# A change to a kernel

A Trainium2 kernel in Tile for eight cores. Each change is traced through the code before it is run; then its result is given, and at the end why.

## The reference

~~~python
import numpy as np
import jax
import jax.numpy as jnp
def _softmax(x, axis=-1):
    return jax.nn.softmax(x, axis=axis)
def _gelu(x):
    return jax.nn.gelu(x, approximate=True)
def _silu(x):
    return jax.nn.silu(x)
def _sigmoid(x):
    return jax.nn.sigmoid(x)
def _layernorm(x, axis=-1, eps=1e-5):
    m = jnp.mean(x, axis=axis, keepdims=True)
    v = jnp.var(x, axis=axis, keepdims=True)
    return (x - m) / jnp.sqrt(v + eps)
def _scatter_add(tgt, idx, src, axis=0):
    return tgt.at[idx].add(src)
def _segment_sum(src, seg, n):
    return jax.ops.segment_sum(src, seg, n)
kernel_name = 'mk_conv_preact_d1_conv_nchw256_d2cb5a'
def setup_float32(seed: int = 0):
    np.random.seed(seed)
    _w = jnp.asarray
    def _rec_inputs():
        import jax
        import jax.numpy as jnp
        _gk = jax.random.key(0)
        x = -0.0003957 + 1 * jax.random.normal(jax.random.fold_in(_gk, 1), (16, 256, 56, 56), jnp.float32)
        return x
    x = _rec_inputs()
    def _L0_conv_setup():
        import jax, jax.numpy as jnp
        import numpy as np
        DIM, K, B, H, W = (256, 7, 16, 56, 56)
        EPS = 1e-05
        def _conv(x, w, pad, groups=1):
            return jax.lax.conv_general_dilated(x, w, window_strides=(1, 1), padding=[(pad, pad), (pad, pad)], dimension_numbers=('NCHW', 'OIHW', 'NCHW'), feature_group_count=groups)
        def _bn(x, g, b, m, v):
            scale = g / jnp.sqrt(v + EPS)
            bias = b - m * scale
            return x * scale[None, :, None, None] + bias[None, :, None, None]
        def _silu(x):
            return x * jax.nn.sigmoid(x)
        key = jax.random.key(0)
        ks = jax.random.split(key, 12)
        f = lambda k_, shp, s=0.05: jax.random.normal(k_, shp, jnp.float32) * s
        d = {'x': jax.random.normal(ks[0], (B, DIM, H, W), jnp.float32), 'w3': f(ks[1], (DIM, DIM, 3, 3)), 'g1': 1.0 + f(ks[2], (DIM,)), 'b1': f(ks[3], (DIM,)), 'm1': f(ks[4], (DIM,)), 'v1': jax.random.uniform(ks[4], (DIM,), jnp.float32) + 0.5, 'w1': f(ks[5], (DIM, DIM, 1, 1)), 'g2': 1.0 + f(ks[6], (DIM,)), 'b2': f(ks[7], (DIM,)), 'm2': f(ks[8], (DIM,)), 'v2': jax.random.uniform(ks[8], (DIM,), jnp.float32) + 0.5, 'dw7': f(ks[9], (DIM, 1, 7, 7)), 'dwk': f(ks[10], (DIM, 1, K, K)), 'g3': 1.0 + f(ks[11], (DIM,)), 'b3': f(ks[11], (DIM,)), 'm3': f(ks[11], (DIM,)), 'v3': jax.random.uniform(ks[11], (DIM,), jnp.float32) + 0.5}
        return d
    _L0_conv_all = _L0_conv_setup()
    _L0_conv_in = {k: v for k, v in _L0_conv_all.items() if k in ('w3', 'g1', 'b1', 'm1', 'v1', 'w1', 'g2', 'b2', 'm2', 'v2', 'dw7', 'dwk', 'g3', 'b3', 'm3', 'v3', )}
    del _L0_conv_all
    return {
        "x": x,
        "L0_conv_w3": _L0_conv_in["w3"],
        "L0_conv_g1": _L0_conv_in["g1"],
        "L0_conv_b1": _L0_conv_in["b1"],
        "L0_conv_m1": _L0_conv_in["m1"],
        "L0_conv_v1": _L0_conv_in["v1"],
        "L0_conv_w1": _L0_conv_in["w1"],
        "L0_conv_g2": _L0_conv_in["g2"],
        "L0_conv_b2": _L0_conv_in["b2"],
        "L0_conv_m2": _L0_conv_in["m2"],
        "L0_conv_v2": _L0_conv_in["v2"],
        "L0_conv_dw7": _L0_conv_in["dw7"],
        "L0_conv_dwk": _L0_conv_in["dwk"],
        "L0_conv_g3": _L0_conv_in["g3"],
        "L0_conv_b3": _L0_conv_in["b3"],
        "L0_conv_m3": _L0_conv_in["m3"],
        "L0_conv_v3": _L0_conv_in["v3"],
    }
def reference_float32(x, L0_conv_w3, L0_conv_g1, L0_conv_b1, L0_conv_m1, L0_conv_v1, L0_conv_w1, L0_conv_g2, L0_conv_b2, L0_conv_m2, L0_conv_v2, L0_conv_dw7, L0_conv_dwk, L0_conv_g3, L0_conv_b3, L0_conv_m3, L0_conv_v3):
    import jax
    import jax.numpy as jnp
    def _L0_conv_ref(x, w3, g1, b1, m1, v1, w1, g2, b2, m2, v2, dw7, dwk, g3, b3, m3, v3):
        import jax, jax.numpy as jnp
        import numpy as np
        DIM, K, B, H, W = (256, 7, 16, 56, 56)
        EPS = 1e-05
        def _conv(x, w, pad, groups=1):
            return jax.lax.conv_general_dilated(x, w, window_strides=(1, 1), padding=[(pad, pad), (pad, pad)], dimension_numbers=('NCHW', 'OIHW', 'NCHW'), feature_group_count=groups)
        def _bn(x, g, b, m, v):
            scale = g / jnp.sqrt(v + EPS)
            bias = b - m * scale
            return x * scale[None, :, None, None] + bias[None, :, None, None]
        def _silu(x):
            return x * jax.nn.sigmoid(x)
        rep = _silu(_bn(_conv(x, w3, 1), g1, b1, m1, v1) + _bn(_conv(x, w1, 0), g2, b2, m2, v2))
        y = rep + _conv(x, dw7, 3, groups=DIM) + _conv(x, dwk, K // 2, groups=DIM)
        return _silu(_bn(y, g3, b3, m3, v3))
    def _gn(v, G=32, eps=1e-5):
        B_, C_, H_, W_ = v.shape
        g = v.reshape(B_, G, C_ // G, H_, W_)
        m = jnp.mean(g, axis=(2, 3, 4), keepdims=True)
        s = jnp.var(g, axis=(2, 3, 4), keepdims=True)
        return ((g - m) / jnp.sqrt(s + eps)).reshape(v.shape)
    def _ln_c(v, eps=1e-6):
        m = jnp.mean(v, axis=1, keepdims=True)
        s = jnp.var(v, axis=1, keepdims=True)
        return (v - m) / jnp.sqrt(s + eps)
    def _ln_t(v, eps=1e-5):
        m = jnp.mean(v, axis=-1, keepdims=True)
        s = jnp.var(v, axis=-1, keepdims=True)
        return (v - m) / jnp.sqrt(s + eps)
    def _to_tokens(v):
        B_, C_, H_, W_ = v.shape
        return v.reshape(B_, C_, H_ * W_).transpose(0, 2, 1)
    def _from_tokens(t, like):
        B_, C_, H_, W_ = like.shape
        return t.transpose(0, 2, 1).reshape(B_, C_, H_, W_)
    x = x + _L0_conv_ref(_gn(x), L0_conv_w3, L0_conv_g1, L0_conv_b1, L0_conv_m1, L0_conv_v1, L0_conv_w1, L0_conv_g2, L0_conv_b2, L0_conv_m2, L0_conv_v2, L0_conv_dw7, L0_conv_dwk, L0_conv_g3, L0_conv_b3, L0_conv_m3, L0_conv_v3)
    return x
_drawn_inputs = setup_float32
def setup_float32(seed=0):
    import zlib
    import numpy as np
    out = dict(_drawn_inputs(seed))
    spreads = {}
    factors = {'L0_conv_b1': 3.752,
     'L0_conv_m1': 3.216,
     'L0_conv_g2': 3.666,
     'L0_conv_b2': 3.26,
     'L0_conv_m2': 3.269,
     'L0_conv_b3': 3.17,
     'L0_conv_m3': 3.018}
    for name, (base, spread) in spreads.items():
        noise = np.random.default_rng([zlib.crc32(name.encode()), seed]).standard_normal(out[name].shape)
        drawn = base * np.exp(spread * noise) if base else spread * noise
        out[name] = jnp.asarray(drawn.astype(out[name].dtype))
    for name, factor in factors.items():
        out[name] = (out[name] * factor).astype(out[name].dtype)
    return out
def setup_inputs():
    return {k: jnp.asarray(v).astype(jnp.bfloat16) for k, v in setup_float32(0).items()}
def reference(**inputs):
    out = reference_float32(**{k: v.astype(jnp.float32) for k, v in inputs.items()})
    return jax.tree.map(lambda v: v.astype(jnp.bfloat16), out)
~~~

## The kernel

This version passes the check below.

~~~python
import concourse.tile as tile
from concourse import mybir, bass
from concourse.libnrt import PhysicalAddress
from concourse.masks import make_identity
from concourse.replica_groups import get_dma_mask_from_physical, logical_to_physical_core_id
BF = mybir.dt.bfloat16
F32 = mybir.dt.float32
ET = mybir.EngineType
AF = mybir.ActivationFunctionType
ALU = mybir.AluOpType
HW = 3136
W = 56
RPC = 8
CH = RPC * W
NCH = 7
PW = 62
PR = 63
BR = 60
PAR = ["g1", "b1", "m1", "v1", "g2", "b2", "m2", "v2", "g3", "b3", "m3", "v3"]
def input_shard_spec():
    return {"x": (("core_a", "core_b", "hbm"), None, None, None)}
def arm_route(arm):
    rank = arm.logical % 8
    lead = (arm.logical - rank) % 128
    pd = logical_to_physical_core_id(lead, arm.node_id_4, trn_type="TRN2")
    return rank, PhysicalAddress.from_phys(pd), get_dma_mask_from_physical(arm.pa.phys, pd)
def kernel(tc, ins, outs):
    nc = tc.nc
    out = outs[0]
    x = ins["x"]
    p_ = {k[len("L0_conv_"):]: v for k, v in ins.items() if k.startswith("L0_conv_")}
    outv = out.rearrange("n c h w -> n c (h w)")
    xv = x.rearrange("n (b p) h w -> p n b (h w)", p=128)
    units = [(i, b) for i in range(2) for b in range(2)]
    NP = len(units) * NCH
    gat = [nc.dram_tensor(f"gat{k}", [8, 128, CH], BF, kind="Internal") for k in range(NP)]
    with tc.sbuf_pool(name="const", bufs=1) as cp, \
            tc.sbuf_pool(name="big", bufs=1) as bp, \
            tc.sbuf_pool(name="rep", bufs=2) as rp, \
            tc.sbuf_pool(name="bsets", bufs=2) as bs, \
            tc.sbuf_pool(name="work", bufs=4) as wp, \
            tc.psum_pool(name="psd", bufs=3) as psd, \
            tc.psum_pool(name="psw", bufs=3) as psw, \
            tc.psum_pool(name="pst", bufs=2) as pst:
        xt = {}
        for i, b in units:
            xt[i, b] = bp.tile([128, HW], BF, name=f"xt{i}{b}")
        w3r, w1r = [], []
        for i, b in units[:2]:
            nc.sync.dma_start(out=xt[i, b][:], in_=xv[:, i, b, :])
        for m in range(2):
            t = bp.tile([128, 2304], BF, name=f"w3r{m}")
            nc.scalar.dma_start(out=t[:], in_=p_["w3"][m * 128:(m + 1) * 128].rearrange("o i kh kw -> o (i kh kw)"))
            w3r.append(t)
            t = bp.tile([128, 256], BF, name=f"w1r{m}")
            nc.scalar.dma_start(out=t[:], in_=p_["w1"][m * 128:(m + 1) * 128].rearrange("o i kh kw -> o (i kh kw)"))
            w1r.append(t)
        par = cp.tile([128, 12, 2], BF, name="par")
        for n, k in enumerate(PAR):
            nc.gpsimd.dma_start(out=par[:, n, :], in_=p_[k].rearrange("(b p) -> p b", p=128))
        ka = cp.tile([128, 8, 56], BF, name="ka")
        kb_ = cp.tile([128, 8, 56], BF, name="kb")
        nc.vector.memset(ka[:], 0.0)
        nc.vector.memset(kb_[:], 0.0)
        for r in range(4):
            for t, k in ((ka, "dw7"), (kb_, "dwk")):
                src = p_[k].rearrange("(s c) o kh kw -> c s (o kh kw)", c=32)
                nc.sync.dma_start(out=t[32 * r:32 * r + 32, :, 0:49 - 7 * r], in_=src[:, :, 7 * r:49])
        for i, b in units[2:]:
            nc.sync.dma_start(out=xt[i, b][:], in_=xv[:, i, b, :])
        ident = cp.tile([128, 128], BF, name="ident")
        make_identity(nc, ident[:])
        G = cp.tile([128, 128], F32, name="G")
        nc.gpsimd.memset(G[:], 0.125)
        g3d = G[:].rearrange("p (a c) -> p a c", c=8)
        nc.gpsimd.affine_select(out=g3d, in_=g3d, compare_op=ALU.is_ge, fill=0.0, base=0,
                                pattern=[[-8, 16], [0, 8]], channel_multiplier=1)
        nc.gpsimd.affine_select(out=g3d, in_=g3d, compare_op=ALU.is_ge, fill=0.0, base=7,
                                pattern=[[8, 16], [0, 8]], channel_multiplier=-1)
        mh = cp.tile([128, 8], F32, name="mh")
        nc.gpsimd.memset(mh[:], -0.5)
        mask32 = cp.tile([128, 32], BF, name="mask32")
        nc.vector.tensor_add(out=mask32[:], in0=ident[:, 0:32], in1=ident[:, 32:64])
        nc.vector.tensor_add(out=mask32[:], in0=mask32[:], in1=ident[:, 64:96])
        nc.vector.tensor_add(out=mask32[:], in0=mask32[:], in1=ident[:, 96:128])
        pf = cp.tile([128, 12, 2], F32, name="pf")
        nc.vector.tensor_copy(out=pf[:], in_=par[:])
        p4 = pf[:].rearrange("p (n q) b -> p n q b", q=4)
        ve = cp.tile([128, 3, 2], F32, name="ve")
        nc.vector.tensor_scalar(out=ve[:], in0=p4[:, :, 3, :], scalar1=1e-5, scalar2=None, op0=ALU.add)
        rs = cp.tile([128, 3, 2], F32, name="rs")
        nc.gpsimd.tensor_tensor(out=rs[:], in0=ve[:], in1=mh[:, 0:6].rearrange("p (a b) -> p a b", b=2), op=ALU.pow)
        sc = cp.tile([128, 3, 2], F32, name="sc")
        nc.vector.tensor_mul(out=sc[:], in0=rs[:], in1=p4[:, :, 0, :])
        bi = cp.tile([128, 3, 2], F32, name="bi")
        nc.vector.tensor_mul(out=bi[:], in0=sc[:], in1=p4[:, :, 2, :])
        nc.vector.tensor_sub(out=bi[:], in0=p4[:, :, 1, :], in1=bi[:])
        b12 = cp.tile([128, 2], F32, name="b12")
        nc.vector.tensor_add(out=b12[:], in0=bi[:, 0, :], in1=bi[:, 1, :])
        xn = {}
        for i, b in units:
            xn[i, b] = bp.tile([128, PR, PW], BF, name=f"xn{i}{b}")
            t = xn[i, b]
            nc.gpsimd.memset(t[:, 0:3, :], 0.0)
            nc.gpsimd.memset(t[:, 59:PR, :], 0.0)
            nc.gpsimd.memset(t[:, 3:59, 0:3], 0.0)
            nc.gpsimd.memset(t[:, 3:59, 59:62], 0.0)
        def norm(i, b):
            st = wp.tile([128, 7, 6], F32, name="st")
            for c in range(7):
                nc.vector.bn_stats(out=st[:, c, :], in_=xt[i, b][:, c * CH:(c + 1) * CH])
            mv = wp.tile([128, 2], F32, name="mv")
            nc.vector.bn_aggr(out=mv[:], in_=st[:])
            ex = wp.tile([128, 2], F32, name="ex")
            nc.vector.tensor_copy(out=ex[:, 0:1], in_=mv[:, 0:1])
            nc.vector.scalar_tensor_tensor(out=ex[:, 1:2], in0=mv[:, 0:1], scalar=mv[:, 0:1], in1=mv[:, 1:2],
                                           op0=ALU.mult, op1=ALU.add)
            ps = pst.tile([128, 512], F32, name="tp")
            nc.tensor.matmul(ps[:, 0:2], lhsT=G[:], rhs=ex[:], start=True, stop=True)
            gm = wp.tile([128, 2], F32, name="gm")
            nc.vector.tensor_copy(out=gm[:], in_=ps[:, 0:2])
            vg = wp.tile([128, 1], F32, name="vg")
            nc.vector.tensor_mul(out=vg[:], in0=gm[:, 0:1], in1=gm[:, 0:1])
            nc.vector.tensor_scalar(out=vg[:], in0=vg[:], scalar1=gm[:, 1:2], scalar2=-1.0, op0=ALU.subtract, op1=ALU.mult)
            nc.vector.tensor_scalar(out=vg[:], in0=vg[:], scalar1=0.0, scalar2=1e-5, op0=ALU.max, op1=ALU.add)
            rstd = wp.tile([128, 1], F32, name="rstd")
            nc.gpsimd.tensor_tensor(out=rstd[:], in0=vg[:], in1=mh[:, 0:1], op=ALU.pow)
            nc.vector.tensor_scalar(out=xn[i, b][:, 3:59, 3:59],
                                    in0=xt[i, b][:].rearrange("p (h w) -> p h w", w=W),
                                    scalar1=gm[:, 0:1], scalar2=rstd[:], op0=ALU.subtract, op1=ALU.mult)
        wT = cp.tile([128, 2, 2, 9, 128], BF, name="wT")
        def dense_weights(m):
            ws = bp.tile([128, 2304], BF, name=f"ws{m}")
            nc.vector.tensor_scalar(out=ws[:], in0=w3r[m][:], scalar1=sc[:, 0, m:m + 1], scalar2=None, op0=ALU.mult)
            t1 = wp.tile([128, 256], F32, name="t1")
            nc.vector.tensor_scalar(out=t1[:], in0=w1r[m][:], scalar1=sc[:, 1, m:m + 1], scalar2=None, op0=ALU.mult)
            v3 = w3r[m][:].rearrange("p (i t) -> p i t", t=9)
            s3 = ws[:].rearrange("p (i t) -> p i t", t=9)
            nc.vector.scalar_tensor_tensor(out=s3[:, :, 4], in0=v3[:, :, 4], scalar=sc[:, 0, m:m + 1], in1=t1[:],
                                           op0=ALU.mult, op1=ALU.add)
            for kb in range(2):
                for t0 in range(0, 9, 5):
                    n = min(5, 9 - t0)
                    ps = pst.tile([128, 1024], BF, name="tp")
                    for t in range(n):
                        nc.tensor.transpose(ps[:, t * 128:(t + 1) * 128], s3[:, kb * 128:(kb + 1) * 128, t0 + t], ident[:])
                    nc.scalar.copy(out=wT[:, kb, m, t0:t0 + n, :].rearrange("p t o -> p (t o)"), in_=ps[:, 0:n * 128])
        kw = cp.tile([128, 8, 56], BF, name="kw")
        wD = cp.tile([128, 16, 7, 32], BF, name="wD")
        def dw_weights():
            nc.gpsimd.tensor_add(out=kw[:], in0=ka[:], in1=kb_[:])
            src = kw[:].rearrange("p s (g t) -> p (s g) t", g=2)[:, :, 0:7]
            nc.vector.tensor_mul(out=wD[:], in0=src.unsqueeze(3).to_broadcast([128, 16, 7, 32]),
                                 in1=mask32[:].unsqueeze(1).unsqueeze(1).to_broadcast([128, 16, 7, 32]))
        norm(0, 0)
        dense_weights(0)
        norm(0, 1)
        dense_weights(1)
        dw_weights()
        norm(1, 0)
        norm(1, 1)
        sets = {}
        def make_sets(i, b):
            t = bs.tile([128, 4, BR, PW], BF, name="bset")
            for r in range(4):
                for j in range(4):
                    n = min(BR, PR - r)
                    nc.sync.dma_start(out=t[32 * r:32 * r + 32, j, 0:n, :], in_=xn[i, b][32 * j:32 * j + 32, r:r + n, :])
            sets[i, b] = t
        groups = [list(range(8))]
        with tc.collective(replica_groups=groups, shared_outs=[g[:] for g in gat], sems=NP) as cc:
            for u, (i, b) in enumerate(units):
                make_sets(i, b)
                rep = rp.tile([128, HW], BF, name="rep")
                for c in range(NCH):
                    ps = psd.tile([128, CH], F32, name="psd")
                    n = 0
                    for kb in range(2):
                        for kh in range(3):
                            for kw_ in range(3):
                                nc.tensor.matmul(ps[:], lhsT=wT[:, kb, b, kh * 3 + kw_, :],
                                                 rhs=xn[i, kb][:, c * RPC + 2 + kh:c * RPC + 2 + kh + RPC, 2 + kw_:2 + kw_ + W],
                                                 start=n == 0, stop=n == 17)
                                n += 1
                    nc.scalar.activation(out=rep[:, c * CH:(c + 1) * CH], in_=ps[:], func=AF.Silu, bias=b12[:, b:b + 1], scale=1.0)
                bt = sets[i, b]
                for c in range(NCH):
                    ps = psw.tile([128, CH], F32, name="psw")
                    for p in range(14):
                        g, d = divmod(p, 7)
                        for j in range(4):
                            nc.tensor.matmul(ps[32 * j:32 * j + 32, :], lhsT=wD[:, (b * 4 + j) * 2 + g, d, :],
                                             rhs=bt[:, j, c * RPC + 4 * g:c * RPC + 4 * g + RPC, d:d + W],
                                             start=p == 0, stop=p == 13, tile_position=(0, 32 * j))
                    cs = slice(c * CH, (c + 1) * CH)
                    t = wp.tile([128, CH], F32, name="t")
                    nc.vector.tensor_add(out=t[:], in0=ps[:], in1=rep[:, cs])
                    y = wp.tile([128, CH], BF, name="y")
                    nc.scalar.activation(out=y[:], in_=t[:], func=AF.Silu, bias=bi[:, 2, b:b + 1], scale=sc[:, 2, b:b + 1])
                    nc.vector.tensor_add(out=xt[i, b][:, cs], in0=xt[i, b][:, cs], in1=y[:])
                for arm in tc.SwitchCoreId([ET.Pool], n=256):
                    rank, tpa, mask = arm_route(arm)
                    if rank == 0 and u == 0:
                        cc.wait_entry_barrier(synchronizes=[g[:] for g in gat])
                    for c in range(NCH):
                        k = u * NCH + c
                        if rank == 0:
                            cc.wait_inc(cc.sems[k], 3 * 16 + 4 * 8, acquire=[gat[k][:]])
                        else:
                            cc.remote_dma(gat[k][rank], xt[i, b][:, c * CH:(c + 1) * CH], remote_sem=cc.sems[k],
                                          pid=tpa.pnc, routing_id=tpa.rid, dma_engine_mask=mask)
                for arm in tc.SwitchCoreId([ET.SP], n=256):
                    if arm.logical % 8 == 0:
                        for c in range(NCH):
                            cs = slice(c * CH, (c + 1) * CH)
                            bsl = slice(b * 128, (b + 1) * 128)
                            nc.sync.dma_start(out=outv[i, bsl, cs], in_=xt[i, b][:, cs])
                            nc.sync.dma_start(out=outv[2 + i:16:2, bsl, cs], in_=gat[u * NCH + c][1:8])
~~~

## The check

Each version is built for the chip and then run in the instruction-level simulator with its race detector on. The run must end, and the outputs must be finite and agree with the reference within bounds. A version can fail by a data race, a semaphore race, a deadlock, NaN or inf, wrong values, a read of memory that it has not written, or a refusal by the build. The simulator fills memory that was never written with NaN and refuses most reads of bytes that still belong to an earlier tile. Tile gives a tile its slot at its first write; tiles of one tag take their slots in the order in which the code first writes them, while other ready work may be reordered; a deadlock over slots is found when the kernel is built.

## Change 1, to the kernel above

~~~diff
--- before.py
+++ after.py
@@ -5,18 +5,18 @@
 from concourse.replica_groups import get_dma_mask_from_physical, logical_to_physical_core_id
 BF = mybir.dt.bfloat16
 F32 = mybir.dt.float32
+HF = mybir.dt.float16
 ET = mybir.EngineType
 AF = mybir.ActivationFunctionType
 ALU = mybir.AluOpType
 HW = 3136
 W = 56
-RPC = 8
-CH = RPC * W
-NCH = 7
 PW = 62
-PR = 63
-BR = 60
+NB = 7
+BW = NB * W
+CHUNKS = [(0, 2), (2, 2), (4, 2), (6, 1)]
 PAR = ["g1", "b1", "m1", "v1", "g2", "b2", "m2", "v2", "g3", "b3", "m3", "v3"]
+GI = [[3, -2, -2, 2, 2, 0], [0, -2, 2, 4, -4, 0], [0, -2, -2, 8, 8, 12]]
 def input_shard_spec():
     return {"x": (("core_a", "core_b", "hbm"), None, None, None)}
 def arm_route(arm):
@@ -32,44 +32,45 @@
     outv = out.rearrange("n c h w -> n c (h w)")
     xv = x.rearrange("n (b p) h w -> p n b (h w)", p=128)
     units = [(i, b) for i in range(2) for b in range(2)]
-    NP = len(units) * NCH
-    gat = [nc.dram_tensor(f"gat{k}", [8, 128, CH], BF, kind="Internal") for k in range(NP)]
+    NC = len(CHUNKS)
+    NP = len(units) * NC
+    gat = [nc.dram_tensor(f"gat{k}", [8, 128, CHUNKS[k % NC][1] * 8 * W], BF, kind="Internal") for k in range(NP)]
+    Z = nc.dram_tensor("ztab", [256, 147], BF, kind="Internal")
     with tc.sbuf_pool(name="const", bufs=1) as cp, \
-            tc.sbuf_pool(name="big", bufs=1) as bp, \
-            tc.sbuf_pool(name="rep", bufs=2) as rp, \
-            tc.sbuf_pool(name="bsets", bufs=2) as bs, \
-            tc.sbuf_pool(name="work", bufs=4) as wp, \
-            tc.psum_pool(name="psd", bufs=3) as psd, \
-            tc.psum_pool(name="psw", bufs=3) as psw, \
-            tc.psum_pool(name="pst", bufs=2) as pst:
-        xt = {}
-        for i, b in units:
-            xt[i, b] = bp.tile([128, HW], BF, name=f"xt{i}{b}")
-        w3r, w1r = [], []
-        for i, b in units[:2]:
-            nc.sync.dma_start(out=xt[i, b][:], in_=xv[:, i, b, :])
+            tc.sbuf_pool(name="stacks", bufs=2) as sp, \
+            tc.sbuf_pool(name="small", bufs=4) as wp, \
+            tc.sbuf_pool(name="evp", bufs=3) as ep, \
+            tc.psum_pool(name="psd", bufs=2) as psd, \
+            tc.psum_pool(name="psw", bufs=2) as psw:
+        xt = {u: cp.tile([128, HW], BF, name=f"xt{u[0]}{u[1]}") for u in units}
+        xn = cp.tile([128, 14, NB, PW], BF, name="xn")
+        V = [cp.tile([128, 6, 58, 14], HF, name=f"V{b}") for b in range(2)]
+        wU = cp.tile([128, 2, 2, 3, 6, 128], HF, name="wU")
+        wD = cp.tile([112, 32, 8, 56], BF, name="wD")
+        dpl = [cp.tile([128, 6, 28, 14], HF, name=f"dpl{h}") for h in range(2)]
+        d4 = cp.tile([128, 3, 392], HF, name="d4")
+        tt = cp.tile([128, 6, 392], HF, name="tt")
+        par = cp.tile([128, 12, 2], BF, name="par")
+        kn = cp.tile([128, 2, 2, 49], BF, name="kn")
+        kz = cp.tile([128, 2, 147], BF, name="kz")
+        setup = tc.sbuf_pool(name="setup", bufs=1)
+        su = setup.__enter__()
+        w3r = [su.tile([128, 2304], BF, name=f"w3r{m}") for m in range(2)]
+        w1r = [su.tile([128, 256], BF, name=f"w1r{m}") for m in range(2)]
+        ws = [su.tile([128, 2304], HF, name=f"ws{m}") for m in range(2)]
+        ident = su.tile([128, 128], BF, name="ident")
+        idn = su.tile([128, 3, 6, 128], HF, name="idn")
+        half = HW // 2
+        nc.sync.dma_start(out=xt[0, 0][:, 0:half], in_=xv[:, 0, 0, 0:half])
+        nc.scalar.dma_start(out=xt[0, 0][:, half:HW], in_=xv[:, 0, 0, half:HW])
+        for n, k in enumerate(("dw7", "dwk")):
+            nc.scalar.dma_start(out=kn[:, n], in_=p_[k].rearrange("(b p) o kh kw -> p b (o kh kw)", p=128))
+        for n, k in enumerate(PAR):
+            (nc.sync if n % 2 else nc.scalar).dma_start(out=par[:, n, :], in_=p_[k].rearrange("(b p) -> p b", p=128))
+        nc.sync.dma_start(out=xt[0, 1][:], in_=xv[:, 0, 1, :])
         for m in range(2):
-            t = bp.tile([128, 2304], BF, name=f"w3r{m}")
-            nc.scalar.dma_start(out=t[:], in_=p_["w3"][m * 128:(m + 1) * 128].rearrange("o i kh kw -> o (i kh kw)"))
-            w3r.append(t)
-            t = bp.tile([128, 256], BF, name=f"w1r{m}")
-            nc.scalar.dma_start(out=t[:], in_=p_["w1"][m * 128:(m + 1) * 128].rearrange("o i kh kw -> o (i kh kw)"))
-            w1r.append(t)
-        par = cp.tile([128, 12, 2], BF, name="par")
-        for n, k in enumerate(PAR):
-            nc.gpsimd.dma_start(out=par[:, n, :], in_=p_[k].rearrange("(b p) -> p b", p=128))
-        ka = cp.tile([128, 8, 56], BF, name="ka")
-        kb_ = cp.tile([128, 8, 56], BF, name="kb")
-        nc.vector.memset(ka[:], 0.0)
-        nc.vector.memset(kb_[:], 0.0)
-        for r in range(4):
-            for t, k in ((ka, "dw7"), (kb_, "dwk")):
-                src = p_[k].rearrange("(s c) o kh kw -> c s (o kh kw)", c=32)
-                nc.sync.dma_start(out=t[32 * r:32 * r + 32, :, 0:49 - 7 * r], in_=src[:, :, 7 * r:49])
-        for i, b in units[2:]:
-            nc.sync.dma_start(out=xt[i, b][:], in_=xv[:, i, b, :])
-        ident = cp.tile([128, 128], BF, name="ident")
-        make_identity(nc, ident[:])
+            nc.scalar.dma_start(out=w3r[m][:], in_=p_["w3"][m * 128:(m + 1) * 128].rearrange("o i kh kw -> o (i kh kw)"))
+            nc.scalar.dma_start(out=w1r[m][:], in_=p_["w1"][m * 128:(m + 1) * 128].rearrange("o i kh kw -> o (i kh kw)"))
         G = cp.tile([128, 128], F32, name="G")
         nc.gpsimd.memset(G[:], 0.125)
         g3d = G[:].rearrange("p (a c) -> p a c", c=8)
@@ -79,44 +80,34 @@
                                 pattern=[[8, 16], [0, 8]], channel_multiplier=-1)
         mh = cp.tile([128, 8], F32, name="mh")
         nc.gpsimd.memset(mh[:], -0.5)
-        mask32 = cp.tile([128, 32], BF, name="mask32")
-        nc.vector.tensor_add(out=mask32[:], in0=ident[:, 0:32], in1=ident[:, 32:64])
-        nc.vector.tensor_add(out=mask32[:], in0=mask32[:], in1=ident[:, 64:96])
-        nc.vector.tensor_add(out=mask32[:], in0=mask32[:], in1=ident[:, 96:128])
-        pf = cp.tile([128, 12, 2], F32, name="pf")
-        nc.vector.tensor_copy(out=pf[:], in_=par[:])
-        p4 = pf[:].rearrange("p (n q) b -> p n q b", q=4)
-        ve = cp.tile([128, 3, 2], F32, name="ve")
-        nc.vector.tensor_scalar(out=ve[:], in0=p4[:, :, 3, :], scalar1=1e-5, scalar2=None, op0=ALU.add)
-        rs = cp.tile([128, 3, 2], F32, name="rs")
-        nc.gpsimd.tensor_tensor(out=rs[:], in0=ve[:], in1=mh[:, 0:6].rearrange("p (a b) -> p a b", b=2), op=ALU.pow)
-        sc = cp.tile([128, 3, 2], F32, name="sc")
-        nc.vector.tensor_mul(out=sc[:], in0=rs[:], in1=p4[:, :, 0, :])
-        bi = cp.tile([128, 3, 2], F32, name="bi")
-        nc.vector.tensor_mul(out=bi[:], in0=sc[:], in1=p4[:, :, 2, :])
-        nc.vector.tensor_sub(out=bi[:], in0=p4[:, :, 1, :], in1=bi[:])
-        b12 = cp.tile([128, 2], F32, name="b12")
-        nc.vector.tensor_add(out=b12[:], in0=bi[:, 0, :], in1=bi[:, 1, :])
-        xn = {}
-        for i, b in units:
-            xn[i, b] = bp.tile([128, PR, PW], BF, name=f"xn{i}{b}")
-            t = xn[i, b]
-            nc.gpsimd.memset(t[:, 0:3, :], 0.0)
-            nc.gpsimd.memset(t[:, 59:PR, :], 0.0)
-            nc.gpsimd.memset(t[:, 3:59, 0:3], 0.0)
-            nc.gpsimd.memset(t[:, 3:59, 59:62], 0.0)
-        def norm(i, b):
+        nc.vector.memset(kz[:], 0.0)
+        nc.vector.memset(wD[:, 0:16].bitcast(F32), 0.0)
+        nc.gpsimd.memset(xn[:, :, :, 0:3], 0.0)
+        nc.gpsimd.memset(xn[:, :, :, 59:62], 0.0)
+        nc.gpsimd.memset(xn[:, 0:3, 0, :], 0.0)
+        nc.gpsimd.memset(xn[:, 11:14, 6, :], 0.0)
+        make_identity(nc, ident[:])
+        for kw_ in range(3):
+            for v in range(6):
+                nc.gpsimd.tensor_scalar(out=idn[:, kw_, v, :], in0=ident[:], scalar1=float(GI[kw_][v]), scalar2=0.0,
+                                        op0=ALU.mult, op1=ALU.add)
+        nc.gpsimd.memset(wD[:, 16:32].bitcast(F32), 0.0)
+        for b in range(2):
+            nc.gpsimd.memset(V[b][:, :, 0:1, :], 0.0)
+            nc.gpsimd.memset(V[b][:, :, 57:58, :], 0.0)
+        for h in range(2):
+            nc.gpsimd.memset(dpl[h][:, 0, :, 0:1], 0.0)
+            nc.gpsimd.memset(dpl[h][:, 5, :, 13:14], 0.0)
+        def stats(i, b):
             st = wp.tile([128, 7, 6], F32, name="st")
             for c in range(7):
-                nc.vector.bn_stats(out=st[:, c, :], in_=xt[i, b][:, c * CH:(c + 1) * CH])
+                nc.vector.bn_stats(out=st[:, c, :], in_=xt[i, b][:, c * 448:(c + 1) * 448])
             mv = wp.tile([128, 2], F32, name="mv")
             nc.vector.bn_aggr(out=mv[:], in_=st[:])
-            ex = wp.tile([128, 2], F32, name="ex")
-            nc.vector.tensor_copy(out=ex[:, 0:1], in_=mv[:, 0:1])
-            nc.vector.scalar_tensor_tensor(out=ex[:, 1:2], in0=mv[:, 0:1], scalar=mv[:, 0:1], in1=mv[:, 1:2],
+            nc.vector.scalar_tensor_tensor(out=mv[:, 1:2], in0=mv[:, 0:1], scalar=mv[:, 0:1], in1=mv[:, 1:2],
                                            op0=ALU.mult, op1=ALU.add)
-            ps = pst.tile([128, 512], F32, name="tp")
-            nc.tensor.matmul(ps[:, 0:2], lhsT=G[:], rhs=ex[:], start=True, stop=True)
+            ps = psw.tile([128, BW], F32, name="psw")
+            nc.tensor.matmul(ps[:, 0:2], lhsT=G[:], rhs=mv[:], start=True, stop=True)
             gm = wp.tile([128, 2], F32, name="gm")
             nc.vector.tensor_copy(out=gm[:], in_=ps[:, 0:2])
             vg = wp.tile([128, 1], F32, name="vg")
@@ -125,94 +116,204 @@
             nc.vector.tensor_scalar(out=vg[:], in0=vg[:], scalar1=0.0, scalar2=1e-5, op0=ALU.max, op1=ALU.add)
             rstd = wp.tile([128, 1], F32, name="rstd")
             nc.gpsimd.tensor_tensor(out=rstd[:], in0=vg[:], in1=mh[:, 0:1], op=ALU.pow)
-            nc.vector.tensor_scalar(out=xn[i, b][:, 3:59, 3:59],
-                                    in0=xt[i, b][:].rearrange("p (h w) -> p h w", w=W),
-                                    scalar1=gm[:, 0:1], scalar2=rstd[:], op0=ALU.subtract, op1=ALU.mult)
-        wT = cp.tile([128, 2, 2, 9, 128], BF, name="wT")
+            nb = wp.tile([128, 1], F32, name="nb")
+            nc.vector.tensor_scalar(out=nb[:], in0=gm[:, 0:1], scalar1=rstd[:], scalar2=-1.0, op0=ALU.mult, op1=ALU.mult)
+            return rstd[:], nb[:]
+        def stack(i, b, rstd, nb):
+            x3 = xt[i, b][:].rearrange("p (k r w) -> p r k w", k=NB, r=8)
+            for o_, i_ in ((xn[:, 3:11, :, 3:59], x3),
+                           (xn[:, 0:3, 1:7, 3:59], x3[:, 5:8, 0:6, :]),
+                           (xn[:, 11:14, 0:6, 3:59], x3[:, 0:3, 1:7, :])):
+                nc.vector.tensor_scalar(out=o_, in0=i_, scalar1=rstd, scalar2=nb, op0=ALU.mult, op1=ALU.add)
+            t = sp.tile([112, 16, NB, PW], BF, name="stk")
+            for g in range(16):
+                nc.sync.dma_start(out=t[:, g].rearrange("p k w -> p (k w)"),
+                                  in_=xn[8 * g:8 * g + 8].rearrange("p r k w -> p (r k w)"))
+            return t
+        def dw_table():
+            nc.vector.tensor_add(out=kz[:, :, 49:98], in0=kn[:, 0], in1=kn[:, 1])
+            nc.sync.dma_start(out=Z[:, :].rearrange("(b p) f -> p b f", p=128), in_=kz[:])
+        def dw_weights(b):
+            z = Z[:, :]
+            for c in range(8):
+                src = bass.AP(z.tensor, (b * 128 + c) * 147, [[7, 14], [8 * 147, 16], [1, 56]])
+                nc.sync.dma_start(out=wD[14 * c:14 * c + 14, 16 * b:16 * b + 16, c, :], in_=src)
+        pf = cp.tile([128, 12, 2], F32, name="pf")
+        ve = cp.tile([128, 3, 2], F32, name="ve")
+        rs = cp.tile([128, 3, 2], F32, name="rs")
+        sc = cp.tile([128, 3, 2], F32, name="sc")
+        bi = cp.tile([128, 3, 2], F32, name="bi")
+        b12 = cp.tile([128, 2], F32, name="b12")
+        def bn_params():
+            nc.vector.tensor_copy(out=pf[:], in_=par[:])
+            p4 = pf[:].rearrange("p (n q) b -> p n q b", q=4)
+            nc.vector.tensor_scalar(out=ve[:], in0=p4[:, :, 3, :], scalar1=1e-5, scalar2=None, op0=ALU.add)
+            nc.gpsimd.tensor_tensor(out=rs[:], in0=ve[:], in1=mh[:, 0:6].rearrange("p (a b) -> p a b", b=2), op=ALU.pow)
+            nc.vector.tensor_mul(out=sc[:], in0=rs[:], in1=p4[:, :, 0, :])
+            nc.vector.tensor_mul(out=bi[:], in0=sc[:], in1=p4[:, :, 2, :])
+            nc.vector.tensor_sub(out=bi[:], in0=p4[:, :, 1, :], in1=bi[:])
+            nc.vector.tensor_add(out=b12[:], in0=bi[:, 0, :], in1=bi[:, 1, :])
         def dense_weights(m):
-            ws = bp.tile([128, 2304], BF, name=f"ws{m}")
-            nc.vector.tensor_scalar(out=ws[:], in0=w3r[m][:], scalar1=sc[:, 0, m:m + 1], scalar2=None, op0=ALU.mult)
+            nc.vector.tensor_scalar(out=ws[m][:], in0=w3r[m][:], scalar1=sc[:, 0, m:m + 1], scalar2=None, op0=ALU.mult)
             t1 = wp.tile([128, 256], F32, name="t1")
             nc.vector.tensor_scalar(out=t1[:], in0=w1r[m][:], scalar1=sc[:, 1, m:m + 1], scalar2=None, op0=ALU.mult)
             v3 = w3r[m][:].rearrange("p (i t) -> p i t", t=9)
-            s3 = ws[:].rearrange("p (i t) -> p i t", t=9)
+            s3 = ws[m][:].rearrange("p (i t) -> p i t", t=9)
             nc.vector.scalar_tensor_tensor(out=s3[:, :, 4], in0=v3[:, :, 4], scalar=sc[:, 0, m:m + 1], in1=t1[:],
                                            op0=ALU.mult, op1=ALU.add)
             for kb in range(2):
-                for t0 in range(0, 9, 5):
-                    n = min(5, 9 - t0)
-                    ps = pst.tile([128, 1024], BF, name="tp")
-                    for t in range(n):
-                        nc.tensor.transpose(ps[:, t * 128:(t + 1) * 128], s3[:, kb * 128:(kb + 1) * 128, t0 + t], ident[:])
-                    nc.scalar.copy(out=wT[:, kb, m, t0:t0 + n, :].rearrange("p t o -> p (t o)"), in_=ps[:, 0:n * 128])
-        kw = cp.tile([128, 8, 56], BF, name="kw")
-        wD = cp.tile([128, 16, 7, 32], BF, name="wD")
-        def dw_weights():
-            nc.gpsimd.tensor_add(out=kw[:], in0=ka[:], in1=kb_[:])
-            src = kw[:].rearrange("p s (g t) -> p (s g) t", g=2)[:, :, 0:7]
-            nc.vector.tensor_mul(out=wD[:], in0=src.unsqueeze(3).to_broadcast([128, 16, 7, 32]),
-                                 in1=mask32[:].unsqueeze(1).unsqueeze(1).to_broadcast([128, 16, 7, 32]))
-        norm(0, 0)
+                for kh in range(3):
+                    ps = psd.tile([128, 3, 512], F32, name="psd")
+                    for kw_ in range(3):
+                        lt = s3[:, kb * 128:(kb + 1) * 128, kh * 3 + kw_]
+                        for h in range(2):
+                            lo = 1 if (h == 0 and kw_ > 0) else 0
+                            hi = 2 if (h == 1 and kw_ == 1) else 3
+                            nc.tensor.matmul(ps[:, h, lo * 128:hi * 128], lhsT=lt, rhs=idn[:, kw_, h * 3 + lo:h * 3 + hi, :],
+                                             start=kw_ == 0, stop=kw_ == 2)
+                    o_ = wU[:, m, kb, kh, :, :].rearrange("p (h v) o -> p h (v o)", h=2)
+                    nc.scalar.mul(out=o_, in_=ps[:, 0:2, 0:384], mul=1.0 / 12.0)
+        def planes(i, b, h, rstd, nb):
+            d = dpl[h]
+            x4 = xt[i, b][:, h * half:(h + 1) * half].rearrange("p (h t q) -> p h t q", h=28, q=4)
+            for k in range(4):
+                nc.scalar.activation(out=d[:, k + 1], in_=x4[:, :, :, k], func=AF.Identity, bias=nb, scale=rstd)
+            nc.scalar.activation(out=d[:, 0, :, 1:14], in_=x4[:, :, 0:13, 3], func=AF.Identity, bias=nb, scale=rstd)
+            nc.scalar.activation(out=d[:, 5, :, 0:13], in_=x4[:, :, 1:14, 0], func=AF.Identity, bias=nb, scale=rstd)
+            nc.vector.tensor_scalar(out=d4[:], in0=d[:, 0:3].rearrange("p k h t -> p k (h t)"), scalar1=4.0, scalar2=None, op0=ALU.mult)
+            D = [d[:, k].rearrange("p h t -> p (h t)") for k in range(6)]
+            o = [V[b][:, v, 1 + 28 * h:29 + 28 * h, :].rearrange("p h t -> p (h t)") for v in range(6)]
+            c, e2, f, g, a_, b_ = [tt[:, k] for k in range(6)]
+            sub, add = nc.vector.tensor_sub, nc.vector.tensor_add
+            sub(out=a_, in0=D[4], in1=d4[:, 2])
+            sub(out=b_, in0=D[3], in1=d4[:, 1])
+            add(out=o[1], in0=a_, in1=b_)
+            sub(out=o[2], in0=a_, in1=b_)
+            sub(out=c, in0=D[4], in1=D[2])
+            sub(out=f, in0=d4[:, 0], in1=d4[:, 2])
+            add(out=o[0], in0=f, in1=c)
+            sub(out=e2, in0=D[3], in1=D[1])
+            sub(out=g, in0=D[5], in1=D[3])
+            nc.vector.tensor_scalar(out=e2, in0=e2, scalar1=2.0, scalar2=None, op0=ALU.mult)
+            add(out=o[3], in0=c, in1=e2)
+            sub(out=o[4], in0=c, in1=e2)
+            sub(out=g, in0=g, in1=e2)
+            sub(out=o[5], in0=g, in1=e2)
+        def dw_step(b, stk, Dn, j):
+            ps = psw.tile([128, BW], F32, name="psw")
+            for d in range(7):
+                for h in range(2):
+                    g = 2 * j + h
+                    lt = wD[:, 16 * b + g].rearrange("p c (o k) -> p k (c o)", k=7)[:, d]
+                    nc.tensor.matmul(ps[64 * h:64 * h + 64, :], lhsT=lt, rhs=stk[:, g, :, d:d + W],
+                                     start=d == 0, stop=d == 6, tile_position=(0, 64 * h))
+            ev = ep.tile([128, BW], BF, name="ev")
+            nc.scalar.copy(out=ev[:], in_=ps[:])
+            nc.scalar.dma_start(out=Dn[16 * j:16 * j + 16].rearrange("p o f -> p (o f)"), in_=ev[:])
+        nrm = {}
+        nrm[0, 0] = stats(0, 0)
+        stk = {}
+        dw_table()
+        stk[0, 0] = stack(0, 0, *nrm[0, 0])
+        dw_weights(0)
+        bn_params()
         dense_weights(0)
-        norm(0, 1)
+        nrm[0, 1] = stats(0, 1)
+        stk[0, 1] = stack(0, 1, *nrm[0, 1])
+        dw_weights(1)
         dense_weights(1)
-        dw_weights()
-        norm(1, 0)
-        norm(1, 1)
-        sets = {}
-        def make_sets(i, b):
-            t = bs.tile([128, 4, BR, PW], BF, name="bset")
-            for r in range(4):
-                for j in range(4):
-                    n = min(BR, PR - r)
-                    nc.sync.dma_start(out=t[32 * r:32 * r + 32, j, 0:n, :], in_=xn[i, b][32 * j:32 * j + 32, r:r + n, :])
-            sets[i, b] = t
+        for b in range(2):
+            nc.sync.dma_start(out=xt[1, b][:], in_=xv[:, 1, b, :])
+        setup.__exit__(None, None, None)
         groups = [list(range(8))]
-        with tc.collective(replica_groups=groups, shared_outs=[g[:] for g in gat], sems=NP) as cc:
-            for u, (i, b) in enumerate(units):
-                make_sets(i, b)
-                rep = rp.tile([128, HW], BF, name="rep")
-                for c in range(NCH):
-                    ps = psd.tile([128, CH], F32, name="psd")
-                    n = 0
-                    for kb in range(2):
-                        for kh in range(3):
-                            for kw_ in range(3):
-                                nc.tensor.matmul(ps[:], lhsT=wT[:, kb, b, kh * 3 + kw_, :],
-                                                 rhs=xn[i, kb][:, c * RPC + 2 + kh:c * RPC + 2 + kh + RPC, 2 + kw_:2 + kw_ + W],
-                                                 start=n == 0, stop=n == 17)
-                                n += 1
-                    nc.scalar.activation(out=rep[:, c * CH:(c + 1) * CH], in_=ps[:], func=AF.Silu, bias=b12[:, b:b + 1], scale=1.0)
-                bt = sets[i, b]
-                for c in range(NCH):
-                    ps = psw.tile([128, CH], F32, name="psw")
-                    for p in range(14):
-                        g, d = divmod(p, 7)
-                        for j in range(4):
-                            nc.tensor.matmul(ps[32 * j:32 * j + 32, :], lhsT=wD[:, (b * 4 + j) * 2 + g, d, :],
-                                             rhs=bt[:, j, c * RPC + 4 * g:c * RPC + 4 * g + RPC, d:d + W],
-                                             start=p == 0, stop=p == 13, tile_position=(0, 32 * j))
-                    cs = slice(c * CH, (c + 1) * CH)
-                    t = wp.tile([128, CH], F32, name="t")
-                    nc.vector.tensor_add(out=t[:], in0=ps[:], in1=rep[:, cs])
-                    y = wp.tile([128, CH], BF, name="y")
-                    nc.scalar.activation(out=y[:], in_=t[:], func=AF.Silu, bias=bi[:, 2, b:b + 1], scale=sc[:, 2, b:b + 1])
-                    nc.vector.tensor_add(out=xt[i, b][:, cs], in0=xt[i, b][:, cs], in1=y[:])
+        with tc.sbuf_pool(name="late", bufs=2, reuse_waits="tile") as lp, \
+                tc.collective(replica_groups=groups, shared_outs=[g[:] for g in gat], sems=NP) as cc:
+            state = {"entered": False}
+            def dw_all(i, b, extra):
+                Dn = lp.tile([128, 8, BW], BF, name="Dn")
+                for j in range(8):
+                    dw_step(b, stk[i, b], Dn, j)
+                    if extra and j % 2 == 1:
+                        extra.pop(0)()
+                return Dn
+            def exchange(u, c0, c1):
+                i, b = units[u]
                 for arm in tc.SwitchCoreId([ET.Pool], n=256):
                     rank, tpa, mask = arm_route(arm)
-                    if rank == 0 and u == 0:
+                    if rank == 0 and not state["entered"]:
                         cc.wait_entry_barrier(synchronizes=[g[:] for g in gat])
-                    for c in range(NCH):
-                        k = u * NCH + c
+                    for c in range(c0, c1):
+                        k = u * NC + c
+                        b0, nb_ = CHUNKS[c]
+                        cs = slice(b0 * 8 * W, (b0 + nb_) * 8 * W)
                         if rank == 0:
                             cc.wait_inc(cc.sems[k], 3 * 16 + 4 * 8, acquire=[gat[k][:]])
                         else:
-                            cc.remote_dma(gat[k][rank], xt[i, b][:, c * CH:(c + 1) * CH], remote_sem=cc.sems[k],
+                            cc.remote_dma(gat[k][rank], xt[i, b][:, cs], remote_sem=cc.sems[k],
                                           pid=tpa.pnc, routing_id=tpa.rid, dma_engine_mask=mask)
+                state["entered"] = True
                 for arm in tc.SwitchCoreId([ET.SP], n=256):
                     if arm.logical % 8 == 0:
-                        for c in range(NCH):
-                            cs = slice(c * CH, (c + 1) * CH)
+                        for c in range(c0, c1):
+                            b0, nb_ = CHUNKS[c]
+                            cs = slice(b0 * 8 * W, (b0 + nb_) * 8 * W)
                             bsl = slice(b * 128, (b + 1) * 128)
                             nc.sync.dma_start(out=outv[i, bsl, cs], in_=xt[i, b][:, cs])
-                            nc.sync.dma_start(out=outv[2 + i:16:2, bsl, cs], in_=gat[u * NCH + c][1:8])
+                            nc.sync.dma_start(out=outv[2 + i:16:2, bsl, cs], in_=gat[u * NC + c][1:8])
+            def dense(u, Dn, extra):
+                i, b = units[u]
+                for c, (b0, nb_) in enumerate(CHUNKS):
+                    R = nb_ * 8
+                    N = R * 14
+                    ps = psd.tile([128, 3, 512], F32, name="psd")
+                    for v in range(6):
+                        for n in range(6):
+                            kb, kh = divmod(n, 3)
+                            nc.tensor.matmul(ps[:, v // 2, (v % 2) * N:(v % 2) * N + N], lhsT=wU[:, b, kb, kh, v, :],
+                                             rhs=V[kb][:, v, b0 * 8 + kh:b0 * 8 + kh + R, :],
+                                             start=n == 0, stop=n == 5)
+                    mt = lp.tile([128, 6, 224], HF, name="m")
+                    m = mt[:].rearrange("p v f -> p (v f)")[:, 0:6 * N].rearrange("p (v f) -> p v f", v=6)
+                    nc.scalar.copy(out=m.rearrange("p (h v) f -> p h (v f)", v=2), in_=ps[:, :, 0:2 * N])
+                    sd = lp.tile([128, 4, 224], HF, name="sd")[:, :, 0:N]
+                    m13, m24 = m[:, 1:5:2, :], m[:, 2:5:2, :]
+                    nc.vector.tensor_add(out=sd[:, 0:2], in0=m13, in1=m24)
+                    nc.vector.tensor_sub(out=sd[:, 2:4], in0=m13, in1=m24)
+                    hs = lp.tile([128, 3, 224], HF, name="hs")[:, :, 0:N]
+                    nc.vector.tensor_scalar(out=hs[:, 0], in0=sd[:, 1], scalar1=0.5, scalar2=None, op0=ALU.mult)
+                    nc.vector.tensor_scalar(out=hs[:, 1], in0=sd[:, 3], scalar1=4.0, scalar2=None, op0=ALU.mult)
+                    nc.vector.tensor_scalar(out=hs[:, 2], in0=sd[:, 1], scalar1=2.0, scalar2=None, op0=ALU.mult)
+                    y4 = lp.tile([128, 4, 224], HF, name="y4")[:, :, 0:N]
+                    t2 = lp.tile([128, 2, 224], HF, name="t2")[:, :, 0:N]
+                    nc.vector.tensor_add(out=t2, in0=m[:, 0:6:5, :], in1=sd[:, 0:3:2, :])
+                    nc.vector.tensor_add(out=y4[:, 0:4:3, :], in0=t2, in1=hs[:, 0:2])
+                    nc.vector.tensor_add(out=y4[:, 1], in0=sd[:, 2], in1=sd[:, 3])
+                    nc.vector.tensor_add(out=y4[:, 2], in0=sd[:, 0], in1=hs[:, 2])
+                    rep = lp.tile([128, 896], BF, name="rep")[:, 0:R * W]
+                    nc.scalar.activation(out=rep.rearrange("p (f q) -> p q f", q=4), in_=y4, func=AF.Silu,
+                                         bias=b12[:, b:b + 1], scale=1.0)
+                    if extra:
+                        extra.pop(0)()
+                    t = lp.tile([128, 896], BF, name="t")[:, 0:R * W]
+                    dv = Dn[:].rearrange("p o (k w) -> p o k w", w=W)[:, ::-1, b0:b0 + nb_, :].rearrange("p o k w -> p k o w")
+                    nc.vector.tensor_add(out=t.rearrange("p (k o w) -> p k o w", k=nb_, o=8),
+                                         in0=rep.rearrange("p (k o w) -> p k o w", k=nb_, o=8), in1=dv)
+                    y = lp.tile([128, 896], BF, name="y")[:, 0:R * W]
+                    nc.scalar.activation(out=y, in_=t, func=AF.Silu, bias=bi[:, 2, b:b + 1], scale=sc[:, 2, b:b + 1])
+                    cs = slice(b0 * 8 * W, (b0 + nb_) * 8 * W)
+                    nc.vector.tensor_add(out=xt[i, b][:, cs], in0=xt[i, b][:, cs], in1=y)
+                    if c == 1:
+                        exchange(u, 0, 2)
+                exchange(u, 2, NC)
+            Dn = {}
+            Dn[0] = dw_all(0, 0, [lambda h=h: planes(0, 0, h, *nrm[0, 0]) for h in range(2)])
+            Dn[1] = dw_all(0, 1, [lambda h=h: planes(0, 1, h, *nrm[0, 1]) for h in range(2)])
+            def prep(b):
+                nrm[1, b] = stats(1, b)
+                stk[1, b] = stack(1, b, *nrm[1, b])
+            dense(0, Dn[0], [lambda: prep(0)])
+            dense(1, Dn[1], [lambda: prep(1)])
+            Dn[2] = dw_all(1, 0, [lambda h=h: planes(1, 0, h, *nrm[1, 0]) for h in range(2)])
+            Dn[3] = dw_all(1, 1, [lambda h=h: planes(1, 1, h, *nrm[1, 1]) for h in range(2)])
+            dense(2, Dn[2], [])
+            dense(3, Dn[3], [])
~~~

### Trace

1. Hunks in order.
 - Constants: `RPC`, `CH`, `NCH`, `PR` and `BR` go. `NB = 7`, `CHUNKS` (2, 2, 2 and 1 blocks of 8 rows), fp16 `HF` and the 3x6 table `GI` arrive.
 - Head: `gat` becomes 16 DRAM buffers with 16 semaphores. DRAM table `Z` is new. Pools become const, stacks (2), small (4), evp (3), setup (1), late (2), psd (2) and psw (2).
 - Setup: loads are reordered; `kz`, `wD`, `xn`, `V` and `dpl` margins are zeroed; `idn` holds scaled identities.
 - `stats`/`stack`: normalised rows go into `xn`, then into a 112-partition `stk`.
 - `dw_table`/`dw_weights`: banded depthwise weights pass through `Z`.
 - `dense_weights`: a width-wise Winograd transform of the weights into `wU`.
 - `planes`: the input transform into `V`. `dw_step`: depthwise matmuls into `Dn`.
 - `exchange` and `dense`: the products, the output transform, SiLU and the residual; the driver calls follow.

2. Space. Const is near 122,000 bytes: `xt` 25,088, `xn` 12,152, `V` 19,488, `wU` 18,432, `wD` 28,672, `dpl` 9,408, `d4` 2,352, `tt` 4,704 and small tiles. Stacks take 2 x 13,888, small about 5,000, evp about 2,700. Setup adds 24,320; late, opened after it closes, adds 2 x 20,160. The peak is about 198,000 bytes against about 212,800, so it fits. PSUM: `[128, 3, 512]` fp32 is three banks, twice, plus two one-bank `psw`: exactly 8 banks.

3. Depthwise band. `Z` rows are 147 long with the summed kernel at 49:98. Partition 14c+r takes `7r + 7o + k`, at most 91+55=146, in bounds. The kernel row is r+o-7; with the output index reversed by `[:, ::-1, ...]`, o'=7-o gives r-o'. Stack row r is input row 8k+r-3, which matches pad 3. Off-diagonal `wD` was zeroed, so channels do not mix. The 112-partition operand and 64-column output at `tile_position=(0, 64 * h)` are consistent, and the two halves use disjoint quadrants of the bank.

4. Is the `Z` read ordered after its write? Both DMAs issue on sync, and the Trainium skill (DMA: Bandwidth & Descriptors) says queue order alone does not order a read after a write. The read goes through `bass.AP(z.tensor, ...)` on the same tensor that the write names, so an automatic dependency has the tensor to work with; whether it sees this raw pattern is not shown. This stays a small risk.

5. Accumulation in `dense_weights`. For h=0, kw_=0 starts columns 0:384, then kw_=1 and 2 add to 128:384. For h=1, kw_=0 starts 0:384, kw_=1 adds 0:256 and kw_=2 adds 0:384. The omitted products have zero `GI` entries. Columns 0:128 of h=0 meet no `stop=True` of their own, though kw_=2 stops the group in their bank; the PSUM page of the Trainium skill says `last_mm` has no observable effect on hardware, and every column read was written. In `dense`, v=1 starts in the bank of v=0 only after that group's six matmuls; the start clears bits, not data. Both close.

6. Input transform. `d4` is 4D0, 4D1, 4D2. Following `planes`:
 - o0 = 4D0-4D2 + D4-D2 = 4D0-5D2+D4.
 - o1 = D4-4D2+D3-4D1; o2 = D4-4D2-D3+4D1.
 - e2 ends as 2(D3-D1), so o3 = D4-D2+2D3-2D1 and o4 = D4-D2-2D3+2D1.
 - o5 = D5-D3-2·e2 = D5-5D3+4D1.
 Each is the usual F(4,3) row at scale 1. The edge columns of planes 0 and 5 are zeroed, and `V` rows 0 and 57 are zeroed; the last chunk reads up to 48+2+8=58. No unwritten read appears.

7. Weight transform. `GI` divided by 12 gives:
 - v0: (1/4, 0, 0).
 - v1: (-1/6, -1/6, -1/6); v2: (-1/6, 1/6, -1/6).
 - v3: (2, 4, 8)/12 = (1/6, 1/3, 2/3); v4: (1/6, -1/3, 2/3).
 - v5: (0, 0, 1).
 The standard v3 row, for an input row at scale 1, is (1/24, 1/12, 1/6). So products 3 and 4 come out at four times standard. Does the output transform undo a factor of four?

8. Output transform. `m13` is m1, m3 and `m24` is m2, m4, so sd0=m1+m2, sd1=m3+m4, sd2=m1-m2, sd3=m3-m4. Then:
 - y0 = m0 + sd0 + 0.5·sd1
 - y1 = sd2 + sd3
 - y2 = sd0 + 2·sd1
 - y3 = m5 + sd2 + 4·sd3
 Standard coefficients on products 3 and 4 are 1, 2, 4, 8. The code's 0.5, 1, 2, 4 undo a factor of two, not four.

9. Numeric test with the single tap w0=1, where y0 must equal D0.
 - m0 = D0 - 1.25D2 + 0.25D4.
 - m1+m2 = -(1/6)(-8D2+2D4) = 1.3333D2 - 0.3333D4.
 - m3+m4 = (1/6)(-2D2+2D4); half of it is -0.1667D2 + 0.1667D4.
 The sum is D0 - 0.0833D2 + 0.0833D4. With `GI` halved in v3 and v4 the last term would be -0.0833D2+0.0833D4 and everything would cancel. The mismatch is real. In y3 the surplus is 8(m3-m4) at standard scale: for tap w2 it is 16/3 times (D3-D1), far above rounding. The 256 input channels feed it, so SiLU receives clearly wrong finite values. Nothing later multiplies by 0.5.

10. Could the surplus overflow fp16 into inf first? Normalised inputs are order 1 and the scaled weights of order 0.1; a product plane sums 768 terms, giving tens to perhaps hundreds, far below fp16's range. The result stays finite.

11. Remaining places. `rstd` and `nb` have four slots for four `stats` calls, so planes of unit 3 still read live tiles. `Dn[2]` first writes after `dense(0)`, which was the last reader of `Dn[0]`; `stk[1, 0]` follows the eight `dw_step` readers of `stk[0, 0]`. `extra` is popped at j=1 and 3, twice, for both halves of `planes`, before `dense` reads `V`. `V` is rewritten for image 1 only after both dense calls of image 0. The exchange counts per k stay 3·16+4·8, one send per rank per k, and chunk widths match `gat`. The partition-regrouping DMAs into `stk` and `Dn` have equal element counts and order; whether the builder takes the differing shapes cannot be settled from the printed lines.

12. Weighing. The factor of two between `GI` columns 3 and 4 and the output coefficients is certain on every schedule and changes every dense output. The raw `Z` access and the regrouping DMAs are only possible faults. The run should end with finite values that disagree with the reference.

Verdict before the run: it gives wrong values (chance of passing: 4 in 100).

### Result

The version gave wrong values.

~~~text
AssertionError: relative error 1.737993e+00 > 2e-2
assert 1.7379925561406144 < 0.02
~~~

## Trying a fix

Steps 7 to 9 found this fault: the relative error 1.737993 against 2e-2 is the surplus left by columns 3 and 4 of `GI`. A repair must supply one matching scale; halving those six entries in one line leaves `hs` and `y4` untouched.

~~~diff
--- before.py
+++ after.py
@@ -17,5 +17,5 @@
 CHUNKS = [(0, 2), (2, 2), (4, 2), (6, 1)]
 PAR = ["g1", "b1", "m1", "v1", "g2", "b2", "m2", "v2", "g3", "b3", "m3", "v3"]
-GI = [[3, -2, -2, 2, 2, 0], [0, -2, 2, 4, -4, 0], [0, -2, -2, 8, 8, 12]]
+GI = [[3, -2, -2, 1, 1, 0], [0, -2, 2, 2, -2, 0], [0, -2, -2, 4, 4, 12]]
 def input_shard_spec():
     return {"x": (("core_a", "core_b", "hbm"), None, None, None)}
~~~

Products 3 and 4 now carry twice the standard scale, which the output coefficients 0.5, 1, 2 and 4 undo exactly. No tile, count or dependency changes, and the smaller products stay well inside fp16. The remaining risk is a fault that the large error hid, such as rounding of the fp16 transform or a wrong depthwise layout; recounting the band, the stack rows and the reversed output index shows none. Chance of passing: 91 in 100.

The patched version passed the check.

The pass confirms that the scale of products 3 and 4 was the fault and that the depthwise path hid no second one; the patched version was not run on a chip. The patch cures the fault, adds no ordering and gives up nothing of the change. The output coefficients could be halved instead, but `y4[:, 1]` would then need its own scaling of `sd[:, 3]`. No other printed table shows the slip.

## Why change 1 failed

The rule is the algebra of the code itself: for each product, the scales of the input, weight and output tables must multiply to those of the convolution. Before the change no such tables existed: nine taps per input block were multiplied directly with rows of `xn`, so no scale had to match. A chip executing the same arithmetic would be wrong too (not run).

The trace in hindsight. Steps 7 to 9 decided it: a factor of four in the weights against two in the output. The recount confirms the single-tap test and the 16/3 surplus of y3. One figure is false. Step 2 says "evp about 2,700", while three slots of 392 bf16 values are 2,352 bytes; the peak still fits. The patched version keeps every line but `GI`, so its pass settles, for this check, the doubt of step 4 about the raw `bass.AP` read of `Z` and that of step 11 about the regrouping DMAs; the builder and the detector accept both. Step 10 is borne out as well: the message reports a finite error.

To carry over. When a change replaces a convolution by a Winograd transform with rescaled tables, multiply the scale of each product through the input, weight and output tables, and test one single-tap kernel by hand.
